# Block-diagonal softmax weights in the attention pass: per-half gate factors and one full-width Pool multiply per group

A Trainium2 kernel in raw Bass, reviewed for correctness before it was run.

## The reference

~~~python
import numpy as np
import jax
import jax.numpy as jnp
def _softmax(x, axis=-1):
    return jax.nn.softmax(x, axis=axis)
def _gelu(x):
    return jax.nn.gelu(x, approximate=True)
def _silu(x):
    return jax.nn.silu(x)
def _sigmoid(x):
    return jax.nn.sigmoid(x)
def _layernorm(x, axis=-1, eps=1e-05):
    m = jnp.mean(x, axis=axis, keepdims=True)
    v = jnp.var(x, axis=axis, keepdims=True)
    return (x - m) / jnp.sqrt(v + eps)
def _scatter_add(tgt, idx, src, axis=0):
    return tgt.at[idx].add(src)
def _segment_sum(src, seg, n):
    return jax.ops.segment_sum(src, seg, n)
kernel_name = 'mk_flamingo_gated_d1_seqx_r8_543a25'
def setup_inputs(seed: int=0):
    np.random.seed(seed)
    _w = jnp.asarray
    def _rec_inputs():
        import jax
        import jax.numpy as jnp
        _rk = jax.random.key(seed)
        x = 7.22e-05 + 1 * jax.random.normal(jax.random.fold_in(_rk, 1), (128, 64, 128), jnp.float32)
        _lenS = 64 - jax.random.randint(jax.random.fold_in(_rk, 7), (128,), 0, max(1, 64 // 4) + 1, jnp.int32)
        _lenS2 = 64 - jax.random.randint(jax.random.fold_in(_rk, 8), (128,), 0, max(1, 64 // 4) + 1, jnp.int32)
        _ctx_1024P = jax.random.normal(jax.random.fold_in(_rk, 11), (128, 16, 128), jnp.float32)
        _ctx_1024c = jax.random.dirichlet(jax.random.fold_in(_rk, 511), 0.3 * jnp.ones((16,), jnp.float32), (128, 64))
        _ctx_1024t = jnp.einsum('bsk,bkd->bsd', _ctx_1024c, _ctx_1024P)
        _ctx_1024t = _ctx_1024t * jax.lax.rsqrt(jnp.mean(jnp.square(_ctx_1024t)) + 1e-12) * 0.953939
        ctx_1024 = 4.13588e-05 + 0.999923 * (_ctx_1024t + 0.3 * jax.random.normal(jax.random.fold_in(_rk, 611), (128, 64, 128), jnp.float32))
        _validS = jnp.arange(64)[None, :] < _lenS[:, None]
        _validS2 = jnp.arange(64)[None, :] < _lenS2[:, None]
        _causal = jnp.tril(jnp.ones((64, 64), dtype=bool))
        mask_BxSxS2_bk1 = jnp.broadcast_to(_validS2[:, None, :], (128, 64, 64))
        _g = jax.random.normal(jax.random.fold_in(_rk, 9001), (2, 1), jnp.float32)
        _g = jnp.sign(_g) * jnp.maximum(jnp.abs(_g), 1.0) + (_g == 0) * 1.0
        g_xattn = _g[0]
        g_ffn = _g[1]
        return (x, ctx_1024, mask_BxSxS2_bk1, g_xattn, g_ffn)
    x, ctx_1024, mask_BxSxS2_bk1, g_xattn, g_ffn = _rec_inputs()
    def _L0_xattn_setup():
        import jax, jax.numpy as jnp
        import numpy as np
        DIM_IN, DIM_Q, DIM_V = (128, 128, 128)
        B, S = (4, 256)
        NEG_INF = 1000000000.0
        key = jax.random.key(seed)
        ks = jax.random.split(key, 11)
        c_q = (6.0 / (DIM_IN + DIM_Q)) ** 0.5
        c_v = (6.0 / (DIM_IN + DIM_V)) ** 0.5
        b_bound = 1.0 / np.sqrt(DIM_IN)
        return {'query': jax.random.normal(ks[0], (B, S, DIM_IN), jnp.float32), 'key': jax.random.normal(ks[1], (B, S, DIM_IN), jnp.float32), 'value': jax.random.normal(ks[2], (B, S, DIM_IN), jnp.float32), 'mask': jax.random.randint(ks[3], (B, S, S), 0, 2).astype(bool), 'Wq': jax.random.uniform(ks[4], (DIM_Q, DIM_IN), jnp.float32, -c_q, c_q), 'bq': jax.random.uniform(ks[5], (DIM_Q,), jnp.float32, -b_bound, b_bound), 'Wk': jax.random.uniform(ks[6], (DIM_Q, DIM_IN), jnp.float32, -c_q, c_q), 'bk': jax.random.uniform(ks[7], (DIM_Q,), jnp.float32, -b_bound, b_bound), 'Wv': jax.random.uniform(ks[8], (DIM_V, DIM_IN), jnp.float32, -c_v, c_v), 'bv': jax.random.uniform(ks[9], (DIM_V,), jnp.float32, -b_bound, b_bound)}
    _L0_xattn_all = _L0_xattn_setup()
    _L0_xattn_in = {k: v for k, v in _L0_xattn_all.items() if k in ('Wq', 'bq', 'Wk', 'bk', 'Wv', 'bv')}
    del _L0_xattn_all
    def _L0_ffn_setup():
        import jax, jax.numpy as jnp
        import numpy as np
        NUM_EXPERTS = 8
        TOP_K = 2
        ROUTE_SCALE = 1.0
        DIM = 128
        HID = 128
        B, S = (2, 512)
        key = jax.random.key(seed)
        ks = jax.random.split(key, 9)
        sc = 0.05
        return {'x': jax.random.normal(ks[0], (B, S, DIM), dtype=jnp.float32), 'gate_w': jax.random.normal(ks[1], (NUM_EXPERTS, DIM), dtype=jnp.float32) * sc, 'w1': jax.random.normal(ks[2], (NUM_EXPERTS, HID, DIM), dtype=jnp.float32) * sc, 'w2': jax.random.normal(ks[3], (NUM_EXPERTS, DIM, HID), dtype=jnp.float32) * sc, 'w3': jax.random.normal(ks[4], (NUM_EXPERTS, HID, DIM), dtype=jnp.float32) * sc, 'sw1': jax.random.normal(ks[5], (HID, DIM), dtype=jnp.float32) * sc, 'sw2': jax.random.normal(ks[6], (DIM, HID), dtype=jnp.float32) * sc, 'sw3': jax.random.normal(ks[7], (HID, DIM), dtype=jnp.float32) * sc, 'expert_bias': jnp.zeros((NUM_EXPERTS,), dtype=jnp.float32)}
    _L0_ffn_all = _L0_ffn_setup()
    _L0_ffn_in = {k: v for k, v in _L0_ffn_all.items() if k in ('gate_w', 'w1', 'w2', 'w3', 'sw1', 'sw2', 'sw3', 'expert_bias')}
    del _L0_ffn_all
    return {'x': x, 'ctx_1024': ctx_1024, 'mask_BxSxS2_bk1': mask_BxSxS2_bk1, 'g_xattn': g_xattn, 'g_ffn': g_ffn, 'L0_xattn_Wq': _L0_xattn_in['Wq'], 'L0_xattn_bq': _L0_xattn_in['bq'], 'L0_xattn_Wk': _L0_xattn_in['Wk'], 'L0_xattn_bk': _L0_xattn_in['bk'], 'L0_xattn_Wv': _L0_xattn_in['Wv'], 'L0_xattn_bv': _L0_xattn_in['bv'], 'L0_ffn_gate_w': _L0_ffn_in['gate_w'], 'L0_ffn_w1': _L0_ffn_in['w1'], 'L0_ffn_w2': _L0_ffn_in['w2'], 'L0_ffn_w3': _L0_ffn_in['w3'], 'L0_ffn_sw1': _L0_ffn_in['sw1'], 'L0_ffn_sw2': _L0_ffn_in['sw2'], 'L0_ffn_sw3': _L0_ffn_in['sw3'], 'L0_ffn_expert_bias': _L0_ffn_in['expert_bias']}
def reference(x, ctx_1024, mask_BxSxS2_bk1, g_xattn, g_ffn, L0_xattn_Wq, L0_xattn_bq, L0_xattn_Wk, L0_xattn_bk, L0_xattn_Wv, L0_xattn_bv, L0_ffn_gate_w, L0_ffn_w1, L0_ffn_w2, L0_ffn_w3, L0_ffn_sw1, L0_ffn_sw2, L0_ffn_sw3, L0_ffn_expert_bias):
    import jax
    import jax.numpy as jnp
    def _L0_xattn_ref(query, key, value, mask, Wq, bq, Wk, bk, Wv, bv):
        import jax, jax.numpy as jnp
        import numpy as np
        DIM_IN, DIM_Q, DIM_V = (128, 128, 128)
        B, S = (4, 256)
        NEG_INF = 1000000000.0
        q = jnp.einsum('bsd,qd->bsq', query, Wq) + bq
        k = jnp.einsum('bsd,qd->bsq', key, Wk) + bk
        v = jnp.einsum('bsd,vd->bsv', value, Wv) + bv
        scale = 1.0 / jnp.sqrt(jnp.asarray(q.shape[-1], q.dtype))
        scores = jnp.einsum('bqd,bkd->bqk', q, k) * scale
        scores = jnp.where(mask, -NEG_INF, scores)
        affinity = jax.nn.softmax(scores, axis=-1)
        out = jnp.einsum('bqk,bkv->bqv', affinity, v)
        return out
    def _L0_ffn_ref(x, gate_w, w1, w2, w3, sw1, sw2, sw3, expert_bias):
        import jax, jax.numpy as jnp
        import numpy as np
        NUM_EXPERTS = 8
        TOP_K = 2
        ROUTE_SCALE = 1.0
        DIM = 128
        HID = 128
        B, S = (2, 512)
        bs, slen, dim = x.shape
        xf = x.reshape(-1, dim)
        scores = jax.nn.sigmoid((xf @ gate_w.T).astype(jnp.float32))
        _, sel = jax.lax.top_k(scores + expert_bias[None, :], TOP_K)
        top_scores = jnp.take_along_axis(scores, sel, axis=1) * ROUTE_SCALE
        flat_sel = sel.reshape(-1)
        order = jnp.argsort(flat_sel, stable=True)
        scores_sorted = top_scores.reshape(-1)[order]
        tok_idx = order // TOP_K
        expert_ids = flat_sel[order]
        routed = xf[tok_idx]
        routed = (routed.astype(jnp.float32) * scores_sorted[:, None]).astype(x.dtype)
        out_r = jnp.zeros_like(routed)
        for e in range(NUM_EXPERTS):
            m = (expert_ids == e)[:, None]
            h = jax.nn.silu(routed @ w1[e].T) * (routed @ w3[e].T)
            out_r = out_r + jnp.where(m, h @ w2[e].T, jnp.zeros((), routed.dtype))
        shared = jax.nn.silu(xf @ sw1.T) * (xf @ sw3.T) @ sw2.T
        out_r = (out_r.astype(jnp.float32) * scores_sorted[:, None]).astype(x.dtype)
        out = shared.at[tok_idx].add(out_r)
        return out.reshape(bs, slen, dim)
    x = x + jnp.tanh(g_xattn[0]) * _L0_xattn_ref(_layernorm(x, axis=-1), ctx_1024, ctx_1024, mask_BxSxS2_bk1, L0_xattn_Wq, L0_xattn_bq, L0_xattn_Wk, L0_xattn_bk, L0_xattn_Wv, L0_xattn_bv)
    x = x + jnp.tanh(g_ffn[0]) * _L0_ffn_ref(_layernorm(x, axis=-1), L0_ffn_gate_w, L0_ffn_w1, L0_ffn_w2, L0_ffn_w3, L0_ffn_sw1, L0_ffn_sw2, L0_ffn_sw3, L0_ffn_expert_bias)
    return x
_drawn_inputs = setup_inputs
def setup_inputs(seed=0):
    import zlib
    import numpy as np
    out = dict(_drawn_inputs(seed))
    spreads = {'L0_ffn_expert_bias': (0.0, 0.345)}
    factors = {'L0_xattn_bq': 5.395, 'L0_xattn_bk': 64.0, 'L0_ffn_gate_w': 3.495}
    for name, (base, spread) in spreads.items():
        noise = np.random.default_rng([zlib.crc32(name.encode()), seed]).standard_normal(out[name].shape)
        drawn = base * np.exp(spread * noise) if base else spread * noise
        out[name] = jnp.asarray(drawn.astype(out[name].dtype))
    for name, factor in factors.items():
        out[name] = (out[name] * factor).astype(out[name].dtype)
    return out
~~~

## The kernel before

This version failed with a data race:

~~~text
RaceCondition: Serialization hazard (Pool instruction with Q7 core 4 reading SBUF partitions 64-79 then Pool instruction with Q7 core 0 reading SBUF partitions 64-79): the earlier instruction is Pool instruction #26 and engine Pool is only synchronized with Pool instructions through #25 when the current instruction issues; two Q7 cores both reading, or both writing, the same 16 SBUF partitions at the same time can corrupt data and hang the Pool engine (seen on trn2 hardware). Make the Pool engine wait for the earlier instruction's completion before it issues the current one.
Earlier instruction:
I-7592 :  PL TensorTensor wait:S[ctx_hi_made]>=3 out=[dt.float32r@ctx_lo_set:[[1024, 128], [1, 512]]] in=[dt.float32@ctx_in_set+1024:[[1536, 128], [1, 512]], dt.float32@ctx_hi_set:[[1024, 128], [1, 512]]] op=AluOpType.subtract  update:S[ctx_lo_made]++1
Current instruction:
I-7596 :  PL TensorTensor out=[dt.float32@diag_set+65600:[[1024, 64], [128, 4], [1, 64]]] in=[dt.float32@probs_set+32768:[[512, 64], [1, 256]], dt.float32@row_scale_set+512:[[8, 64], [1, 4], [0, 64]]] op=AluOpType.mult  update:S[diag_made]++1
~~~

~~~python
from contextlib import ExitStack
import numpy as np
import concourse.bass as bass
from concourse import mybir
F32 = mybir.dt.float32
F32R = mybir.dt.float32r
U8 = mybir.dt.uint8
ALU = mybir.AluOpType
ACT = mybir.ActivationFunctionType
X = mybir.AxisListType.X
P = 128
BATCHES, SEQ, DIM = 128, 64, 128
EXPERTS, TOP_K = 8, 2
TOKENS = BATCHES * SEQ
TILE = P
TILES = 4
GROUP = TILES * TILE
GROUPS = TOKENS // GROUP
PAIR = TILE // SEQ
HALVES = 2
PER_HALF = EXPERTS // HALVES
SHARED = EXPERTS
SHARED_COLS = 2 * DIM + EXPERTS
EPS = 1e-5
SCALE = float(np.float32(1.0) / np.sqrt(np.float32(DIM)))
MASKED = -1e9 / SCALE
W13 = 0
W2 = W13 + 2 * EXPERTS * DIM
WSH = W2 + EXPERTS * DIM
WSH2 = WSH + SHARED_COLS
WCOLS = WSH2 + DIM
class Queue:
    def __init__(self):
        self.steps = []
        self.seen = {}
    def wait(self, *marks):
        for sem, value in marks:
            if self.seen.get(id(sem), 0) < value:
                self.seen[id(sem)] = value
                self.steps.append(lambda eng, s=sem, v=value: eng.wait_ge(s.handle, v))
    def do(self, instruction):
        self.steps.append(instruction)
    def make(self, sem, instruction, by=1):
        sem.value += by
        self.steps.append(lambda eng: instruction(eng).then_inc(sem.handle, by))
        return (sem, sem.value)
    def play(self, eng):
        for step in self.steps:
            step(eng)
class Counter:
    def __init__(self, handle):
        self.handle = handle
        self.value = 0
class Slot:
    def __init__(self, ap):
        self.ap = ap
        self.readers = []
def build(nc, x, ctx_t, mask, w_qkv, b_qk, bv_row, bias_row, gates, w_moe, out):
    stack = ExitStack()
    with stack:
        def sb(name, shape, dt=F32):
            return stack.enter_context(nc.sbuf_tensor(name, shape, dt))
        def sem(name):
            return Counter(stack.enter_context(nc.semaphore(name)))
        def ring(name, n, shape, dt=F32):
            whole = sb(name, [P, n] + shape, dt)
            return [Slot(whole[:, i]) for i in range(n)]
        rows = sb("rows", [P, GROUPS * TILES, DIM])
        ctx_in = ring("ctx_in", 3, [GROUP])
        ctx_hi, ctx_lo = ring("ctx_hi", 2, [GROUP], F32R), ring("ctx_lo", 2, [GROUP], F32R)
        normed = ring("normed", 2, [TILES, DIM])
        nT_hi, nT_lo = ring("nT_hi", 2, [GROUP], F32R), ring("nT_lo", 2, [GROUP], F32R)
        qT, kT = ring("qT", 2, [GROUP]), ring("kT", 2, [GROUP])
        vals = ring("vals", 2, [TILES, DIM])
        scores = ring("scores", 2, [TILES, SEQ])
        probs = ring("probs", 2, [TILES, SEQ])
        diag = ring("diag", 2, [TILES, TILE])
        diagT = ring("diagT", 2, [TILES, TILE])
        y_sb = ring("y_sb", 1, [GROUP])
        act = ring("act", 3, [PER_HALF, DIM])
        hid = ring("hid", 4, [PER_HALF, DIM])
        raw = sb("raw", [P, WCOLS])
        w_hi, w_lo = sb("w_hi", [P, WCOLS], F32R), sb("w_lo", [P, WCOLS], F32R)
        hT_hi, hT_lo = sb("hT_hi", [P, EXPERTS + 2, GROUP], F32R), sb("hT_lo", [P, EXPERTS + 2, GROUP], F32R)
        qkv_raw = sb("qkv_raw", [P, 3 * DIM])
        qkv_hi, qkv_lo = sb("qkv_hi", [P, 3 * DIM], F32R), sb("qkv_lo", [P, 3 * DIM], F32R)
        bqk = sb("bqk", [P, 2])
        bv_all = sb("bv_all", [P, DIM])
        bias_all = sb("bias_all", [P, EXPERTS])
        gate_in, gate_t = sb("gate_in", [P, 2]), sb("gate_t", [P, 2])
        mask_sb = sb("mask_sb", [P, GROUPS * TILES, SEQ], U8)
        keep = sb("keep", [P, GROUPS * TILES, SEQ], U8)
        ident = sb("ident", [P, P])
        lower, upper = sb("lower", [P, TILES, EXPERTS, EXPERTS]), sb("upper", [P, TILES, EXPERTS, EXPERTS])
        neg_half = sb("neg_half", [P, TILES])
        stats = ring("stats", 2, [TILES, 6])
        moments = ring("moments", 2, [TILES, 2])
        var_eps, rstd = ring("var_eps", 2, [TILES]), ring("rstd", 2, [TILES])
        row_max, row_sum, row_inv = ring("row_max", 2, [TILES]), ring("row_sum", 2, [TILES]), ring("row_inv", 2, [TILES])
        row_scale = ring("row_scale", 2, [TILES])
        th = ring("th", 2, [TILES, EXPERTS])
        sig = ring("sig", 2, [TILES, EXPERTS])
        ranked = ring("ranked", 2, [TILES, EXPERTS])
        over, least = ring("over", 2, [TILES, EXPERTS, EXPERTS]), ring("least", 2, [TILES, EXPERTS, EXPERTS])
        rank, chosen = ring("rank", 2, [TILES, EXPERTS]), ring("chosen", 2, [TILES, EXPERTS])
        s1, s2 = ring("s1", 2, [TILES, EXPERTS]), ring("s2", 2, [TILES, EXPERTS])
        banks = [Slot(stack.enter_context(nc.psum_tensor(f"bank{i}", [P, GROUP], F32))[:, :]) for i in range(8)]
        x_in = [sem(f"x_in{g}") for g in range(GROUPS)]
        ctx_come = [sem(f"ctx_come{i}") for i in range(3)]
        small_in, mask_in, w_in, qkv_in, gates_in = (sem(n) for n in ("small_in", "mask_in", "w_in", "qkv_in", "gates_in"))
        ident_made, tri_made, half_made, zero_made, fill_made = (
            sem(n) for n in ("ident_made", "tri_made", "half_made", "zero_made", "fill_made"))
        keep_made, tanh_g, qkv_split_hi, qkv_split_lo, w_split_hi, w_split_lo = (
            sem(n) for n in ("keep_made", "tanh_g", "qkv_split_hi", "qkv_split_lo", "w_split_hi", "w_split_lo"))
        stats_made, moments_made, eps_added, rstd_made, normed_made = (
            sem(n) for n in ("stats_made", "moments_made", "eps_added", "rstd_made", "normed_made"))
        ctx_hi_made, ctx_lo_made = sem("ctx_hi_made"), sem("ctx_lo_made")
        nT_done, nT_hi_made, nT_lo_made = sem("nT_done"), sem("nT_hi_made"), sem("nT_lo_made")
        k_done, v_done, q_done = sem("k_done"), sem("v_done"), sem("q_done")
        k_made, v_made, q_made = sem("k_made"), sem("v_made"), sem("q_made")
        scores_done, scores_made, max_made, shifted, exp_made = (
            sem(n) for n in ("scores_done", "scores_made", "max_made", "shifted", "exp_made"))
        sum_made, inv_made, scale_made, diag_made = (sem(n) for n in ("sum_made", "inv_made", "scale_made", "diag_made"))
        diagT_done, diagT_made, attn_done, rows_made = (
            sem(n) for n in ("diagT_done", "diagT_made", "attn_done", "rows_made"))
        up_done, gate_done, act_made, prod_made, hid_made = (
            sem(n) for n in ("up_done", "gate_done", "act_made", "prod_made", "hid_made"))
        sh_done, sh_act_made, th_made, sh_hid_made = (sem(n) for n in ("sh_done", "sh_act_made", "th_made", "sh_hid_made"))
        sig_made, ranked_made, over_made, least_made, tie_made, rank_made, chosen_made, s1_made, s2_made = (
            sem(n) for n in ("sig_made", "ranked_made", "over_made", "least_made", "tie_made", "rank_made",
                             "chosen_made", "s1_made", "s2_made"))
        hT_done, hT_hi_made, hT_lo_made = sem("hT_done"), sem("hT_hi_made"), sem("hT_lo_made")
        y_done, y_made, yT_done, result_made = sem("y_done"), sem("y_made"), sem("yT_done"), sem("result_made")
        stored = sem("stored")
        sp, pe, dve, act_q, pool = Queue(), Queue(), Queue(), Queue(), Queue()
        row_of = lambda g: rows[:, TILES * g:TILES * (g + 1), :]
        x_tiles = x.rearrange("(t p) d -> p t d", p=P)
        out_tiles = out.rearrange("(t p) d -> p t d", p=P)
        x_there, ctx_there = {}, {}
        def load_x(g):
            x_there[g] = sp.make(x_in[g], lambda e: e.dma_start(row_of(g), x_tiles[:, TILES * g:TILES * (g + 1), :]), 16)
        def load_ctx(g):
            slot = ctx_in[g % 3]
            sp.wait(*slot.readers)
            ctx_there[g] = sp.make(ctx_come[g % 3], lambda e: e.dma_start(slot.ap, ctx_t[:, g * GROUP:(g + 1) * GROUP]), 16)
        load_x(0)
        load_ctx(0)
        qkv_there = sp.make(qkv_in, lambda e: e.dma_start(qkv_raw[:, :], w_qkv), 16)
        sp.make(small_in, lambda e: e.dma_start(bqk[:, :], b_qk), 16)
        sp.make(small_in, lambda e: e.dma_start(bv_all[:, :], bv_row.to_broadcast([P, DIM])), 16)
        small_there = sp.make(small_in, lambda e: e.dma_start(bias_all[:, :], bias_row.to_broadcast([P, EXPERTS])), 16)
        gates_there = sp.make(gates_in, lambda e: e.dma_start(gate_in[:, :], gates.to_broadcast([P, 2])), 16)
        load_x(1)
        load_ctx(1)
        mask_there = sp.make(mask_in, lambda e: e.dma_start(mask_sb[:, :, :], mask), 16)
        w_there = sp.make(w_in, lambda e: e.dma_start(raw[:, :], w_moe), 16)
        zeroed = pool.make(ident_made, lambda e: e.memset(ident[:, :], 0.0))
        pool.wait(zeroed)
        ident_there = pool.make(ident_made, lambda e: e.affine_select(
            out=ident[:, :], in_=ident[:, :], compare_op=ALU.not_equal, fill=1.0, base=0, pattern=[[-1, P]],
            channel_multiplier=1))
        half_there = pool.make(half_made, lambda e: e.memset(neg_half[:, :], -0.5))
        for slot in diag:
            diag_zeroed = pool.make(zero_made, lambda e, s=slot: e.memset(s.ap, 0.0))
        tri_made_ones = [pool.make(tri_made, lambda e, t=t: e.memset(t[:, :, :, :], 1.0)) for t in (lower, upper)]
        pool.wait(*tri_made_ones)
        for t, sign in ((lower, 1), (upper, -1)):
            tri_there = pool.make(tri_made, lambda e, t=t, sign=sign: e.affine_select(
                out=t[:, :, :, :], in_=t[:, :, :, :], compare_op=ALU.is_gt, fill=0.0, base=0,
                pattern=[[0, TILES], [sign, EXPERTS], [-sign, EXPERTS]], channel_multiplier=0))
        act_q.wait(gates_there)
        tanh_there = act_q.make(tanh_g, lambda e: e.activation(gate_t[:, :], gate_in[:, :], ACT.Tanh))
        def split(hi_queue, lo_queue, there, src, hi, lo, hi_sem, lo_sem):
            hi_queue.wait(*there)
            if hi_queue is act_q:
                hi_there = hi_queue.make(hi_sem, lambda e: e.activation(hi, src, ACT.Copy))
            else:
                hi_there = hi_queue.make(hi_sem, lambda e: e.tensor_copy(hi, src))
            lo_queue.wait(hi_there)
            lo_there = lo_queue.make(lo_sem, lambda e: e.tensor_tensor(lo, src, hi.bitcast(F32), ALU.subtract))
            return hi_there, lo_there
        qkv_split = split(dve, dve, [qkv_there], qkv_raw[:, :], qkv_hi[:, :], qkv_lo[:, :], qkv_split_hi, qkv_split_lo)
        def passes(w_pair, m_pair, out_ap, first=True, last=True):
            order = ((w_pair[0], m_pair[0]), (w_pair[0], m_pair[1]), (w_pair[1], m_pair[0]))
            return [lambda e, w=w, m=m, a=(first and n == 0), b=(last and n == 2): e.matmul(out_ap, w, m, start=a, stop=b)
                    for n, (w, m) in enumerate(order)]
        def run(queue, instructions, sem_=None):
            for ins in instructions[:-1]:
                queue.do(ins)
            if sem_ is None:
                queue.do(instructions[-1])
                return None
            return queue.make(sem_, instructions[-1])
        rstd_there, moments_there, normed_there = {}, {}, {}
        def norm_stats(n, g, rows_there):
            st, mo, ve, rs = (r[n % 2] for r in (stats, moments, var_eps, rstd))
            dve.wait(*rows_there)
            src = row_of(g)
            for t in range(TILES):
                made = dve.make(stats_made, lambda e, t=t: e.bn_stats(st.ap[:, t, :], src[:, t, :]))
            dve.wait(made)
            dve.wait(*mo.readers)
            for t in range(TILES):
                moments_there[n] = dve.make(moments_made, lambda e, t=t: e.bn_aggr(mo.ap[:, t, :], st.ap[:, t, :]))
            pool.wait(moments_there[n], half_there)
            pool.wait(*rs.readers)
            eps_there = pool.make(eps_added, lambda e: e.tensor_scalar(ve.ap, mo.ap[:, :, 1], EPS, None, ALU.add))
            pool.wait(eps_there)
            rstd_there[n] = pool.make(rstd_made, lambda e: e.tensor_tensor(rs.ap, ve.ap, neg_half[:, :], ALU.pow))
        def norm_apply(n, g):
            dst, mo, rs = normed[n % 2], moments[n % 2], rstd[n % 2]
            dve.wait(rstd_there[n])
            dve.wait(*dst.readers)
            src = row_of(g)
            for t in range(TILES):
                normed_there[n] = dve.make(normed_made, lambda e, t=t: e.tensor_scalar(
                    dst.ap[:, t, :], src[:, t, :], mo.ap[:, t, 0:1], rs.ap[:, t:t + 1], ALU.subtract, ALU.mult))
            mo.readers = rs.readers = [normed_there[n]]
        nT_turned = {}
        def norm_turn(n, bank):
            src = normed[n % 2]
            pe.wait(normed_there[n], ident_there)
            pe.wait(*bank.readers)
            nT_turned[n] = run(pe, [lambda e, t=t: e.transpose(bank.ap[:, t * TILE:(t + 1) * TILE], src.ap[:, t, :], ident[:, :])
                                    for t in range(TILES)], nT_done)
            src.readers = [nT_turned[n]]
        nT_there = {}
        def norm_split(n, bank):
            hi, lo = nT_hi[n % 2], nT_lo[n % 2]
            act_q.wait(*hi.readers)
            dve.wait(*lo.readers)
            nT_there[n] = split(act_q, dve, [nT_turned[n]], bank.ap, hi.ap, lo.ap, nT_hi_made, nT_lo_made)
            bank.readers = [nT_there[n][1]]
        nT_bank, q_bank, k_bank, v_bank, s_bank, dT_bank, at_bank = banks[:7]
        ctx_split, q_there, k_there, v_there, exp_there = {}, {}, {}, {}, {}
        scale_there, diag_there, diagT_there, rows_there = {}, {}, {}, {}
        def split_ctx(g):
            hi, lo, src = ctx_hi[g % 2], ctx_lo[g % 2], ctx_in[g % 3]
            act_q.wait(*hi.readers)
            pool.wait(*lo.readers)
            ctx_split[g] = split(act_q, pool, [ctx_there[g]], src.ap, hi.ap, lo.ap, ctx_hi_made, ctx_lo_made)
            src.readers = [ctx_split[g][1]]
        def project_kv(g):
            hi, lo = ctx_hi[g % 2], ctx_lo[g % 2]
            pe.wait(*qkv_split, *ctx_split[g])
            pe.wait(*k_bank.readers)
            w = (qkv_hi[:, DIM:2 * DIM], qkv_lo[:, DIM:2 * DIM])
            k_ready = run(pe, passes(w, (hi.ap, lo.ap), k_bank.ap), k_done)
            pe.wait(*v_bank.readers)
            w = (qkv_hi[:, 2 * DIM:], qkv_lo[:, 2 * DIM:])
            steps = []
            for t in range(TILES):
                at = slice(t * TILE, (t + 1) * TILE)
                steps += passes((hi.ap[:, at], lo.ap[:, at]), w, v_bank.ap[:, t * DIM:(t + 1) * DIM])
            v_ready = run(pe, steps, v_done)
            hi.readers = lo.readers = [v_ready]
            k, v = kT[g % 2], vals[g % 2]
            act_q.wait(k_ready, small_there)
            act_q.wait(*k.readers)
            k_there[g] = act_q.make(k_made, lambda e: e.activation(k.ap, k_bank.ap, ACT.Identity, bias=bqk[:, 1:2]))
            k_bank.readers = [k_there[g]]
            dve.wait(v_ready, small_there)
            dve.wait(*v.readers)
            v_there[g] = dve.make(v_made, lambda e: e.tensor_tensor(
                v.ap, v_bank.ap.rearrange("p (t d) -> p t d", t=TILES),
                bv_all[:, :].unsqueeze(1).to_broadcast([P, TILES, DIM]), ALU.add))
            v_bank.readers = [v_there[g]]
        def project_q(g):
            hi, lo, q = nT_hi[g % 2], nT_lo[g % 2], qT[g % 2]
            pe.wait(*nT_there[g])
            pe.wait(*q_bank.readers)
            q_ready = run(pe, passes((qkv_hi[:, :DIM], qkv_lo[:, :DIM]), (hi.ap, lo.ap), q_bank.ap), q_done)
            hi.readers = lo.readers = [q_ready]
            act_q.wait(q_ready)
            act_q.wait(*q.readers)
            q_there[g] = act_q.make(q_made, lambda e: e.activation(q.ap, q_bank.ap, ACT.Identity, bias=bqk[:, 0:1]))
            q_bank.readers = [q_there[g]]
        max_there, scores_ready = {}, {}
        def make_scores(g):
            q, k = qT[g % 2], kT[g % 2]
            pe.wait(q_there[g], k_there[g])
            pe.wait(*s_bank.readers)
            steps = []
            for t in range(TILES):
                for b in range(PAIR):
                    at = slice(t * TILE + b * SEQ, t * TILE + (b + 1) * SEQ)
                    steps.append(lambda e, at=at, t=t, b=b: e.matmul(
                        s_bank.ap[b * SEQ:(b + 1) * SEQ, t * SEQ:(t + 1) * SEQ], q.ap[:, at], k.ap[:, at],
                        start=True, stop=True))
            scores_ready[g] = run(pe, steps, scores_done)
            q.readers = k.readers = [scores_ready[g]]
        def mask_scores(g):
            sc, mx = scores[g % 2], row_max[g % 2]
            kept = keep[:, TILES * g:TILES * (g + 1), :]
            pool.wait(*sc.readers)
            filled = pool.make(fill_made, lambda e: e.memset(sc.ap, MASKED))
            dve.wait(mask_there)
            keep_there = dve.make(keep_made, lambda e: e.tensor_scalar(
                kept, mask_sb[:, TILES * g:TILES * (g + 1), :], 0.0, None, ALU.is_equal))
            dve.wait(scores_ready[g], filled, keep_there)
            made = dve.make(scores_made, lambda e: e.copy_predicated(
                sc.ap, kept, s_bank.ap[:, :TILES * SEQ].rearrange("p (t k) -> p t k", t=TILES)))
            s_bank.readers = [made]
            dve.wait(made)
            dve.wait(*mx.readers)
            max_there[g] = dve.make(max_made, lambda e: e.reduce_max(mx.ap, sc.ap, X))
            pool.wait(max_there[g])
            off = pool.make(shifted, lambda e: e.tensor_tensor(
                sc.ap, sc.ap, mx.ap.unsqueeze(2).to_broadcast([P, TILES, SEQ]), ALU.subtract))
            mx.readers = [off]
            pr = probs[g % 2]
            act_q.wait(off)
            act_q.wait(*pr.readers)
            exp_there[g] = act_q.make(exp_made, lambda e: e.activation(pr.ap, sc.ap, ACT.Exp, scale=SCALE))
            sc.readers = [exp_there[g]]
        def normalise(g):
            pr, sm, iv, rs, dg = probs[g % 2], row_sum[g % 2], row_inv[g % 2], row_scale[g % 2], diag[g % 2]
            dve.wait(exp_there[g])
            dve.wait(*iv.readers)
            summed = dve.make(sum_made, lambda e: e.reduce_sum(sm.ap, pr.ap, X))
            dve.wait(summed)
            inverted = dve.make(inv_made, lambda e: e.reciprocal(iv.ap, sm.ap))
            dve.wait(inverted, tanh_there)
            dve.wait(*rs.readers)
            scale_there[g] = dve.make(scale_made, lambda e: e.tensor_scalar(rs.ap, iv.ap, gate_t[:, 0:1], None, ALU.mult))
            iv.readers = [scale_there[g]]
            pool.wait(scale_there[g], diag_zeroed)
            pool.wait(*dg.readers)
            for b in range(PAIR):
                at = slice(b * SEQ, (b + 1) * SEQ)
                diag_there[g] = pool.make(diag_made, lambda e, at=at: e.tensor_tensor(
                    dg.ap[at, :, at], pr.ap[at], rs.ap[at].unsqueeze(2).to_broadcast([SEQ, TILES, SEQ]), ALU.mult))
            pr.readers = rs.readers = [diag_there[g]]
        def turn_probs(g):
            dg, dt = diag[g % 2], diagT[g % 2]
            pe.wait(diag_there[g])
            pe.wait(*dT_bank.readers)
            turned = run(pe, [lambda e, t=t: e.transpose(dT_bank.ap[:, t * TILE:(t + 1) * TILE], dg.ap[:, t, :], ident[:, :])
                              for t in range(TILES)], diagT_done)
            dg.readers = [turned]
            act_q.wait(turned)
            act_q.wait(*dt.readers)
            diagT_there[g] = act_q.make(diagT_made, lambda e: e.activation(
                dt.ap, dT_bank.ap.rearrange("p (t c) -> p t c", t=TILES), ACT.Copy))
            dT_bank.readers = [diagT_there[g]]
        def attend(g):
            dt, v = diagT[g % 2], vals[g % 2]
            pe.wait(diagT_there[g], v_there[g])
            pe.wait(*at_bank.readers)
            attended = run(pe, [lambda e, t=t: e.matmul(at_bank.ap[:, t * DIM:(t + 1) * DIM], dt.ap[:, t, :], v.ap[:, t, :],
                                                        start=True, stop=True) for t in range(TILES)], attn_done)
            dt.readers = v.readers = [attended]
            dve.wait(attended, normed_there[g])
            rows_there[g] = dve.make(rows_made, lambda e: e.tensor_tensor(
                row_of(g), row_of(g), at_bank.ap.rearrange("p (t d) -> p t d", t=TILES), ALU.add))
            at_bank.readers = [rows_there[g]]
        w_split = {}
        def split_weights(c):
            at = slice(c * GROUP, min((c + 1) * GROUP, WCOLS))
            w_split[c] = split(act_q, pool, [w_there], raw[:, at], w_hi[:, at], w_lo[:, at], w_split_hi, w_split_lo)
        for s in range(GROUPS + 3):
            now, last, before, oldest = s, s - 1, s - 2, s - 3
            has = lambda g: 0 <= g < GROUPS
            if s + 2 < GROUPS:
                load_x(s + 2)
                load_ctx(s + 2)
            if has(now):
                norm_stats(now, now, [x_there[now]])
            if has(last):
                norm_turn(last, nT_bank)
                norm_split(last, nT_bank)
            if has(oldest):
                turn_probs(oldest)
            if has(before):
                make_scores(before)
                mask_scores(before)
            if has(now):
                norm_apply(now, now)
                split_ctx(now)
            if has(last):
                project_kv(last)
            if has(before):
                normalise(before)
            if has(last):
                project_q(last)
            if has(oldest):
                attend(oldest)
            if 1 <= s and (s - 1) * GROUP < WCOLS:
                split_weights(s - 1)
        up_banks, gate_banks, hT_banks, y_bank, side_bank = banks[0:2], banks[2:4], banks[4:6], banks[6], banks[7]
        all_weights = [m for pair in w_split.values() for m in pair]
        units = 0
        th_there, sh_act_there, s1_there, s2_there, sh_hid_there = {}, {}, {}, {}, {}
        hid_count = 0
        def shared_layer1(g, pair):
            nonlocal units
            n = GROUPS + g
            hi, lo = nT_hi[n % 2], nT_lo[n % 2]
            u = units
            units += 1
            pe.wait(*nT_there[n], *all_weights)
            ac, hd = act[act_turn(g, pair)], sh_hid[g % 2]
            for i in range(2):
                t = 2 * pair + i
                bank = (up_banks, gate_banks)[i][u % 2]
                at = slice(t * TILE, (t + 1) * TILE)
                out_ap = bank.ap[:, :SHARED_COLS]
                pe.wait(*bank.readers)
                w = slice(WSH, WSH + SHARED_COLS)
                ready = run(pe, passes((hi.ap[:, at], lo.ap[:, at]), (w_hi[:, w], w_lo[:, w]), out_ap), sh_done)
                act_q.wait(ready)
                act_q.wait(*ac.readers)
                if t == 0:
                    act_q.wait(*th[g % 2].readers)
                th_there[g] = act_q.make(th_made, lambda e, bank=bank, t=t: e.activation(
                    th[g % 2].ap[:, t, :], bank.ap[:, 2 * DIM:SHARED_COLS], ACT.Tanh, scale=0.5))
                silu = act_q.make(sh_act_made, lambda e, bank=bank, i=i: e.activation(
                    ac.ap[:, i, :], bank.ap[:, :DIM], ACT.Silu))
                dve.wait(silu)
                if t == 0:
                    dve.wait(*hd.readers)
                sh_hid_there[g] = dve.make(sh_hid_made, lambda e, bank=bank, i=i, t=t: e.tensor_tensor(
                    hd.ap[:, t, :], ac.ap[:, i, :], bank.ap[:, DIM:2 * DIM], ALU.mult))
                bank.readers = [sh_hid_there[g]]
            ac.readers = [sh_hid_there[g]]
        turns = 0
        def act_turn(*_):
            nonlocal turns
            turns += 1
            return (turns - 1) % 3
        sh_hid = ring("sh_hid", 2, [TILES, DIM])
        def route(g):
            i = g % 2
            dve.wait(th_there[g])
            dve.wait(*sig[i].readers)
            a = dve.make(sig_made, lambda e: e.tensor_scalar(sig[i].ap, th[i].ap, 0.5, 0.5, ALU.mult, ALU.add))
            th[i].readers = [a]
            dve.wait(a, small_there)
            b = dve.make(ranked_made, lambda e: e.tensor_tensor(
                ranked[i].ap, sig[i].ap, bias_all[:, :].unsqueeze(1).to_broadcast([P, TILES, EXPERTS]), ALU.add))
            dve.wait(b)
            full = [P, TILES, EXPERTS, EXPERTS]
            other, own = ranked[i].ap.unsqueeze(2).to_broadcast(full), ranked[i].ap.unsqueeze(3).to_broadcast(full)
            dve.wait(*over[i].readers)
            c = dve.make(over_made, lambda e: e.tensor_tensor(over[i].ap, other, own, ALU.is_gt))
            d = dve.make(least_made, lambda e: e.tensor_tensor(least[i].ap, other, own, ALU.is_ge))
            pool.wait(c, d, tri_there)
            f = pool.make(tie_made, lambda e: e.tensor_tensor(over[i].ap, over[i].ap, upper[:, :, :, :], ALU.mult))
            h = pool.make(tie_made, lambda e: e.tensor_tensor(least[i].ap, least[i].ap, lower[:, :, :, :], ALU.mult))
            pool.wait(f, h)
            k = pool.make(tie_made, lambda e: e.tensor_tensor(over[i].ap, over[i].ap, least[i].ap, ALU.add))
            dve.wait(k)
            r = dve.make(rank_made, lambda e: e.reduce_sum(rank[i].ap, over[i].ap, X))
            over[i].readers = [r]
            dve.wait(r)
            ch = dve.make(chosen_made, lambda e: e.tensor_scalar(chosen[i].ap, rank[i].ap, float(TOP_K), None, ALU.is_lt))
            dve.wait(ch)
            dve.wait(*s1[i].readers)
            s1_there[g] = dve.make(s1_made, lambda e: e.tensor_tensor(s1[i].ap, chosen[i].ap, sig[i].ap, ALU.mult))
            sig[i].readers = [s1_there[g]]
            dve.wait(s1_there[g])
            dve.wait(*s2[i].readers)
            s2_there[g] = dve.make(s2_made, lambda e: e.tensor_tensor(s2[i].ap, s1[i].ap, s1[i].ap, ALU.mult))
        hid_there = {}
        def layer1(g, u):
            nonlocal units, hid_count
            t, half = u // HALVES, u % HALVES
            n = GROUPS + g
            hi, lo = nT_hi[n % 2], nT_lo[n % 2]
            at = slice(t * TILE, (t + 1) * TILE)
            up, gt = up_banks[units % 2], gate_banks[units % 2]
            units += 1
            pe.wait(*nT_there[n], *all_weights)
            ready = []
            for m, (bank, made) in enumerate(((up, up_done), (gt, gate_done))):
                c = W13 + (half * 2 + m) * PER_HALF * DIM
                w = slice(c, c + PER_HALF * DIM)
                pe.wait(*bank.readers)
                ready.append(run(pe, passes((hi.ap[:, at], lo.ap[:, at]), (w_hi[:, w], w_lo[:, w]), bank.ap), made))
            if u == TILES * HALVES - 1:
                hi.readers = lo.readers = [ready[1]]
            ac, hd = act[act_turn()], hid[hid_count % 4]
            hid_count += 1
            act_q.wait(ready[0], s1_there[g])
            act_q.wait(*ac.readers)
            for j in range(PER_HALF):
                e_ = half * PER_HALF + j
                silu = act_q.make(act_made, lambda e, j=j, e_=e_: e.activation(
                    ac.ap[:, j, :], up.ap[:, j * DIM:(j + 1) * DIM], ACT.Silu, scale=s1[g % 2].ap[:, t, e_:e_ + 1]))
            up.readers = [silu]
            s1[g % 2].readers = [silu]
            dve.wait(silu, ready[1])
            dve.wait(*hd.readers)
            prod = dve.make(prod_made, lambda e: e.tensor_tensor(
                hd.ap, ac.ap, gt.ap.rearrange("p (j d) -> p j d", j=PER_HALF), ALU.mult))
            ac.readers = gt.readers = [prod]
            pool.wait(prod, s2_there[g])
            es = slice(half * PER_HALF, (half + 1) * PER_HALF)
            hid_there[g, u] = pool.make(hid_made, lambda e: e.tensor_tensor(
                hd.ap, hd.ap, s2[g % 2].ap[:, t, es].unsqueeze(2).to_broadcast([P, PER_HALF, DIM]), ALU.mult))
            s2[g % 2].readers = [hid_there[g, u]]
            waiting.append((hd, hid_there[g, u], slice(half * PER_HALF, (half + 1) * PER_HALF), at, g))
        waiting, turned_count = [], 0
        hT_there = {}
        y_ready = {}
        def turn_hidden():
            nonlocal turned_count
            hd, there, slots, at, g = waiting.pop(0)
            bank = hT_banks[turned_count % 2]
            turned_count += 1
            pe.wait(there)
            pe.wait(*bank.readers)
            turned = run(pe, [lambda e, j=j: e.transpose(bank.ap[:, j * TILE:(j + 1) * TILE], hd.ap[:, j, :], ident[:, :])
                              for j in range(4)], hT_done)
            hd.readers = [turned]
            if at is None:
                hi, lo, src = hT_hi[:, slots, :], hT_lo[:, slots, :], bank.ap
                free = y_ready.get(g - 2)
            else:
                hi, lo, src = hT_hi[:, slots, at], hT_lo[:, slots, at], bank.ap.rearrange("p (j c) -> p j c", j=PER_HALF)
                free = y_ready.get(g - 1)
            if free:
                act_q.wait(free)
                dve.wait(free)
            pair = split(act_q, dve, [turned], src, hi, lo, hT_hi_made, hT_lo_made)
            bank.readers = [pair[1]]
            hT_there[g] = pair
        yT_there = {}
        def layer2(g):
            pe.wait(*hT_there[g])
            pe.wait(*y_bank.readers)
            steps = []
            order = [SHARED] + list(range(EXPERTS))
            for k, e_ in enumerate(order):
                c = WSH2 if e_ == SHARED else W2 + e_ * DIM
                slot = SHARED + g % 2 if e_ == SHARED else e_
                w = slice(c, c + DIM)
                steps += passes((w_hi[:, w], w_lo[:, w]), (hT_hi[:, slot, :], hT_lo[:, slot, :]), y_bank.ap,
                                first=(k == 0), last=(k == len(order) - 1))
            y_ready[g] = run(pe, steps, y_done)
            act_q.wait(y_ready[g], tanh_there)
            act_q.wait(*y_sb[0].readers)
            yT_there[g] = act_q.make(y_made, lambda e: e.activation(y_sb[0].ap, y_bank.ap, ACT.Copy, scale=gate_t[:, 1:2]))
            y_bank.readers = [yT_there[g]]
        def finish(g):
            pe.wait(yT_there[g])
            pe.wait(*side_bank.readers)
            turned = run(pe, [lambda e, t=t: e.transpose(side_bank.ap[:, t * DIM:(t + 1) * DIM],
                                                         y_sb[0].ap[:, t * TILE:(t + 1) * TILE], ident[:, :])
                              for t in range(TILES)], yT_done)
            y_sb[0].readers = [turned]
            dve.wait(turned, normed_there[GROUPS + g])
            made = dve.make(result_made, lambda e: e.tensor_tensor(
                row_of(g), row_of(g), side_bank.ap.rearrange("p (t d) -> p t d", t=TILES), ALU.add))
            side_bank.readers = [made]
            sp.wait(made)
            return sp.make(stored, lambda e: e.dma_start(out_tiles[:, TILES * g:TILES * (g + 1), :], row_of(g)), 16)
        def prepare(g, part):
            if g >= GROUPS:
                return
            n = GROUPS + g
            if part == 0:
                norm_stats(n, g, [rows_there[g]])
            elif part == 1:
                norm_apply(n, g)
            elif part == 2:
                norm_turn(n, side_bank)
                norm_split(n, side_bank)
            elif part == 3:
                shared_layer1(g, 0)
            elif part == 4:
                shared_layer1(g, 1)
                route(g)
                waiting.append((sh_hid[g % 2], sh_hid_there[g], SHARED + g % 2, None, g))
        for part in range(5):
            prepare(0, part)
        for g in range(GROUPS):
            for u in range(TILES * HALVES):
                layer1(g, u)
                if u == 2 and g:
                    layer2(g - 1)
                if u == 3 and g:
                    finish(g - 1)
                if u >= 1:
                    prepare(g + 1, u - 1)
                while len(waiting) > 2:
                    turn_hidden()
        while waiting:
            turn_hidden()
        layer2(GROUPS - 1)
        all_stored = finish(GROUPS - 1)
        sp.wait(all_stored)
        block = stack.enter_context(nc.Block())
        block.sync(sp.play)
        block.tensor(pe.play)
        block.vector(dve.play)
        block.scalar(act_q.play)
        block.gpsimd(pool.play)
def kernel(**inputs):
    import concourse.bacc as bacc
    from concourse.bass_utils import run_bass_kernel_spmd
    a = {k: np.asarray(v) for k, v in inputs.items()}
    down = lambda w: w.transpose(2, 0, 1)
    w1, w3 = (down(a[f"L0_ffn_w{i}"]).reshape(DIM, HALVES, PER_HALF * DIM) for i in (1, 3))
    w13 = np.stack([w1, w3], axis=2).reshape(DIM, -1)
    w_moe = np.concatenate([w13, down(a["L0_ffn_w2"]).reshape(DIM, -1), a["L0_ffn_sw1"].T, a["L0_ffn_sw3"].T,
                            a["L0_ffn_gate_w"].T, a["L0_ffn_sw2"].T], axis=1)
    arrays = {
        "x": a["x"].reshape(TOKENS, DIM),
        "ctx_t": a["ctx_1024"].reshape(TOKENS, DIM).T,
        "mask": a["mask_BxSxS2_bk1"].reshape(TOKENS // TILE, TILE, SEQ).transpose(1, 0, 2),
        "w_qkv": np.concatenate([a[f"L0_xattn_W{n}"].T for n in "qkv"], axis=1),
        "b_qk": np.stack([a["L0_xattn_bq"], a["L0_xattn_bk"]], axis=1),
        "bv_row": a["L0_xattn_bv"].reshape(1, DIM),
        "bias_row": a["L0_ffn_expert_bias"].reshape(1, EXPERTS),
        "gates": np.stack([a["g_xattn"], a["g_ffn"]], axis=1),
        "w_moe": w_moe,
    }
    arrays = {k: np.ascontiguousarray(v) for k, v in arrays.items()}
    nc = bacc.Bacc("TRN2", target_bir_lowering=False, num_devices=1)
    aps = [nc.dram_tensor(k, v.shape, mybir.dt.from_np(v.dtype), kind="ExternalInput").ap() for k, v in arrays.items()]
    out = nc.dram_tensor("out", (TOKENS, DIM), F32, kind="ExternalOutput").ap()
    build(nc, *aps, out)
    r = run_bass_kernel_spmd(nc, [arrays], core_ids=[0])
    return r.results[0]["out"].reshape(BATCHES, SEQ, DIM)
~~~

## The change

The change removes the Pool instructions that start at partition 64, so each Pool core stays on its own partitions. A per-partition selector `own_half` is built once and multiplied by the tanh gate into `gate_own`. Each group's row scale then carries one factor per half, which is zero for the half that is not the row's own. A single 128-partition multiply writes the whole block-diagonal tile, zeros included, so the initial clearing of `diag` is no longer needed.

~~~diff
--- before.py
+++ after.py
@@ -91,14 +91,15 @@
         mask_sb = sb("mask_sb", [P, GROUPS * TILES, SEQ], U8)
         keep = sb("keep", [P, GROUPS * TILES, SEQ], U8)
         ident = sb("ident", [P, P])
         lower, upper = sb("lower", [P, TILES, EXPERTS, EXPERTS]), sb("upper", [P, TILES, EXPERTS, EXPERTS])
+        own_half, gate_own = sb("own_half", [P, PAIR]), sb("gate_own", [P, PAIR])
         neg_half = sb("neg_half", [P, TILES])
         stats = ring("stats", 2, [TILES, 6])
         moments = ring("moments", 2, [TILES, 2])
         var_eps, rstd = ring("var_eps", 2, [TILES]), ring("rstd", 2, [TILES])
         row_max, row_sum, row_inv = ring("row_max", 2, [TILES]), ring("row_sum", 2, [TILES]), ring("row_inv", 2, [TILES])
-        row_scale = ring("row_scale", 2, [TILES])
+        row_scale = ring("row_scale", 2, [TILES, PAIR])
         th = ring("th", 2, [TILES, EXPERTS])
         sig = ring("sig", 2, [TILES, EXPERTS])
         ranked = ring("ranked", 2, [TILES, EXPERTS])
         over, least = ring("over", 2, [TILES, EXPERTS, EXPERTS]), ring("least", 2, [TILES, EXPERTS, EXPERTS])
@@ -107,12 +108,12 @@
         banks = [Slot(stack.enter_context(nc.psum_tensor(f"bank{i}", [P, GROUP], F32))[:, :]) for i in range(8)]
         x_in = [sem(f"x_in{g}") for g in range(GROUPS)]
         ctx_come = [sem(f"ctx_come{i}") for i in range(3)]
         small_in, mask_in, w_in, qkv_in, gates_in = (sem(n) for n in ("small_in", "mask_in", "w_in", "qkv_in", "gates_in"))
-        ident_made, tri_made, half_made, zero_made, fill_made = (
-            sem(n) for n in ("ident_made", "tri_made", "half_made", "zero_made", "fill_made"))
-        keep_made, tanh_g, qkv_split_hi, qkv_split_lo, w_split_hi, w_split_lo = (
-            sem(n) for n in ("keep_made", "tanh_g", "qkv_split_hi", "qkv_split_lo", "w_split_hi", "w_split_lo"))
+        ident_made, tri_made, half_made, own_made, fill_made = (
+            sem(n) for n in ("ident_made", "tri_made", "half_made", "own_made", "fill_made"))
+        keep_made, tanh_g, gate_own_made, qkv_split_hi, qkv_split_lo, w_split_hi, w_split_lo = (
+            sem(n) for n in ("keep_made", "tanh_g", "gate_own_made", "qkv_split_hi", "qkv_split_lo", "w_split_hi", "w_split_lo"))
         stats_made, moments_made, eps_added, rstd_made, normed_made = (
             sem(n) for n in ("stats_made", "moments_made", "eps_added", "rstd_made", "normed_made"))
         ctx_hi_made, ctx_lo_made = sem("ctx_hi_made"), sem("ctx_lo_made")
         nT_done, nT_hi_made, nT_lo_made = sem("nT_done"), sem("nT_hi_made"), sem("nT_lo_made")
@@ -159,18 +160,25 @@
         ident_there = pool.make(ident_made, lambda e: e.affine_select(
             out=ident[:, :], in_=ident[:, :], compare_op=ALU.not_equal, fill=1.0, base=0, pattern=[[-1, P]],
             channel_multiplier=1))
         half_there = pool.make(half_made, lambda e: e.memset(neg_half[:, :], -0.5))
-        for slot in diag:
-            diag_zeroed = pool.make(zero_made, lambda e, s=slot: e.memset(s.ap, 0.0))
+        half_ones = pool.make(own_made, lambda e: e.memset(own_half[:, :], 1.0))
+        pool.wait(half_ones)
+        for b, (base, step) in enumerate(((SEQ - 1, -1), (-SEQ, 1))):
+            own_there = pool.make(own_made, lambda e, b=b, base=base, step=step: e.affine_select(
+                out=own_half[:, b:b + 1], in_=own_half[:, b:b + 1], compare_op=ALU.is_ge, fill=0.0, base=base,
+                pattern=[[0, 1]], channel_multiplier=step))
         tri_made_ones = [pool.make(tri_made, lambda e, t=t: e.memset(t[:, :, :, :], 1.0)) for t in (lower, upper)]
         pool.wait(*tri_made_ones)
         for t, sign in ((lower, 1), (upper, -1)):
             tri_there = pool.make(tri_made, lambda e, t=t, sign=sign: e.affine_select(
                 out=t[:, :, :, :], in_=t[:, :, :, :], compare_op=ALU.is_gt, fill=0.0, base=0,
                 pattern=[[0, TILES], [sign, EXPERTS], [-sign, EXPERTS]], channel_multiplier=0))
         act_q.wait(gates_there)
         tanh_there = act_q.make(tanh_g, lambda e: e.activation(gate_t[:, :], gate_in[:, :], ACT.Tanh))
+        dve.wait(tanh_there, own_there)
+        gate_own_there = dve.make(gate_own_made, lambda e: e.tensor_scalar(
+            gate_own[:, :], own_half[:, :], gate_t[:, 0:1], None, ALU.mult))
         def split(hi_queue, lo_queue, there, src, hi, lo, hi_sem, lo_sem):
             hi_queue.wait(*there)
             if hi_queue is act_q:
                 hi_there = hi_queue.make(hi_sem, lambda e: e.activation(hi, src, ACT.Copy))
@@ -319,18 +327,20 @@
             dve.wait(*iv.readers)
             summed = dve.make(sum_made, lambda e: e.reduce_sum(sm.ap, pr.ap, X))
             dve.wait(summed)
             inverted = dve.make(inv_made, lambda e: e.reciprocal(iv.ap, sm.ap))
-            dve.wait(inverted, tanh_there)
+            dve.wait(inverted, gate_own_there)
             dve.wait(*rs.readers)
-            scale_there[g] = dve.make(scale_made, lambda e: e.tensor_scalar(rs.ap, iv.ap, gate_t[:, 0:1], None, ALU.mult))
+            full = [P, TILES, PAIR]
+            scale_there[g] = dve.make(scale_made, lambda e: e.tensor_tensor(
+                rs.ap, iv.ap.unsqueeze(2).to_broadcast(full), gate_own[:, :].unsqueeze(1).to_broadcast(full), ALU.mult))
             iv.readers = [scale_there[g]]
-            pool.wait(scale_there[g], diag_zeroed)
+            pool.wait(scale_there[g])
             pool.wait(*dg.readers)
-            for b in range(PAIR):
-                at = slice(b * SEQ, (b + 1) * SEQ)
-                diag_there[g] = pool.make(diag_made, lambda e, at=at: e.tensor_tensor(
-                    dg.ap[at, :, at], pr.ap[at], rs.ap[at].unsqueeze(2).to_broadcast([SEQ, TILES, SEQ]), ALU.mult))
+            full4 = [P, TILES, PAIR, SEQ]
+            diag_there[g] = pool.make(diag_made, lambda e: e.tensor_tensor(
+                dg.ap.rearrange("p t (b k) -> p t b k", b=PAIR), pr.ap.unsqueeze(2).to_broadcast(full4),
+                rs.ap.unsqueeze(3).to_broadcast(full4), ALU.mult))
             pr.readers = rs.readers = [diag_there[g]]
         def turn_probs(g):
             dg, dt = diag[g % 2], diagT[g % 2]
             pe.wait(diag_there[g])
~~~

## The check

The check is the build for the chip, then a run in the instruction-level simulator with its race detector on. The run must end, and the outputs must be finite and agree with the reference within bounds. The ways it can end:

A. it passes
B. a data race: two accesses to the same memory (SBUF, PSUM or DRAM) that nothing orders, a PSUM bank conflict among them
C. a semaphore race: a wait that different increments can meet, or an increment or clear that is not ordered with a wait and can change what the wait sees
D. deadlock or hang: instructions wait on each other for ever, whether the build finds the cycle, the simulator stops, or the run times out
E. NaN or inf turns up in an output or on the way
F. wrong values: finite, but they differ from the reference by more than the check allows
G. a read of memory that was never written or still holds another tile's data, or an access out of bounds
H. the build refuses the kernel: no space, an operand or instruction that the hardware rules do not allow, or a check of the builder such as low-precision accumulation
I. the chip stops the program with an error

## The review, before the run

**The changed lines**

- Selector: the first column keeps 1.0 where 63 - p >= 0, the second where p - 64 >= 0. Both selects follow `pool.wait(half_ones)`. `own_made` reaches 3, and DVE waits for 3. Safe.
- `gate_own`: DVE waits for the tanh and the selector. Neither depends on DVE, so this early wait cannot close a cycle.
- `row_scale` is now [4, 2]. Both broadcasts have shape [P, 4, 2], and `rs.readers` still covers reuse. Safe.
- The diag multiply writes 4 x 2 x 64 = 512 columns on all partitions, so dropping the memset leaves nothing unwritten. Off-half entries are a finite exp times zero. Three free dimensions match the `other`/`own` broadcasts in `route`, which already built.
- Pool cores: every Pool operand now spans 128 partitions. The Trainium skill's GPSIMD Engine Reference gives core k its own 16 partitions in that case, so the earlier hazard is closed.
- Space: by hand count about 209,300 bytes per partition, under the roughly 208 KiB usable. The change adds under 100 bytes.

**Rings in the attention loop**

The earlier run stopped in `normalise(0)` at s = 2, so `attend` has never been exercised. Each ring whose reuse is guarded by its list of readers needs its last reader recorded before the next writer is queued.

- `normed`, `nT_hi`/`nT_lo`, `ctx_hi`/`ctx_lo`: the reader of g is queued one step after g is written, and the writer of g+2 comes later. Safe.
- `kT`, `qT`: written at step g+1, read by `make_scores(g)` at g+2, rewritten at g+3. Safe.
- `scores`, `probs`, `diag`, `diagT`: the reader is queued before the next writer of the slot. Safe.
- `ctx_in`: three slots, and the reload waits for the Pool subtract, which itself waited for the ACT copy. Safe.
- PSUM banks: each has a reader mark waited on before reuse. In the splits DVE waits for ACT, so the two never read one bank together.

**`vals` is the exception, and the place that deserves the least trust**

It is `ring("vals", 2, [TILES, DIM])`. `project_kv(g)` writes slot g % 2 at step g+1. `attend(g)` reads it at step g+3. `project_kv(g+2)` also runs at step g+3, on the same slot, and the loop queues `project_kv(last)` before `attend(oldest)`.

Take s = 3, with last = 2 and oldest = 0, both on `vals[0]`:

1. `project_kv(2)` queues `dve.wait(v_ready, small_there)` and `dve.wait(*v.readers)`. `v.readers` is still empty, because `attend(0)` has not been queued. DVE may therefore write group 2's values once `v_done` reaches 3.
2. PE next queues `project_q(2)`, then `attend(0)` with `pe.wait(diagT_there[g], v_there[g])`. `v_there[0]` means `v_made` >= 1. PE has already waited for 2 through `v_bank.readers`, so this adds nothing.
3. The write to `vals[0]` is the increment that takes `v_made` to 3. PE waits for that only in `project_kv(3)`, a step later. `attended` for group 0 is not waited on by DVE until after its write, at `rows_there[0]`.

The DVE write and the PE read of `vals[0]` are thus unordered in both directions. Whichever comes first in time, the detector sees two accesses with no path between them. If DVE wins, group 0's probabilities also multiply group 2's values. The pattern repeats up to g = 13. Three slots, or queueing `attend(oldest)` before `project_kv(last)`, would close it.

**Numerics and the second pass**

Masked fill, all-masked rows, tie order in the ranking and s1/s2 scaling agree with the reference on reading. Near ties in top-k carry a small risk. A semaphore race looks unlikely: DMA waits use full totals, and `ctx_come` has one transfer in flight per semaphore.

A 2%, B 93%, C 0.5%, D 0.5%, E 0.5%, F 1.5%, G 0.5%, H 1%, I 0.5%

Forecast: B.

## The result

The version failed with a data race.

~~~text
RaceCondition: Single-core race (core 0)
WRITE(vals) without proper synchronization with prior op READ(vals) which is PE instruction #87, but this WRITE is only synchronized with PE instructions through #83.
Prior Instruction I-252 :  PE Matmult wait:S[diagT_made]>=1 out=[dt.float32@bank6_set:[[512, 128], [1, 128]]] in=[dt.float32@vals_set:[[1024, 128], [1, 128]], dt.float32@diagT_set:[[1024, 128], [1, 128]]] start_tensor_calc=True stop_tensor_calc=True tile_size=(128, 128) tile_position=(0, 0) 
Current Instruction I-3827 : DVE TensorTensor wait:S[v_done]>=3 out=[dt.float32@vals_set:[[1024, 128], [1, 512]]] in=[dt.float32@bank3_set:[[512, 128], [1, 512]], dt.float32@bv_all_set:[[128, 128], [0, 4], [1, 128]]] op=AluOpType.add  update:S[v_made]++1
~~~

## The repair

A later version passed the same check. Against the failing version:

~~~diff
--- before.py
+++ after.py
@@ -71,7 +71,7 @@
         normed = ring("normed", 2, [TILES, DIM])
         nT_hi, nT_lo = ring("nT_hi", 2, [GROUP], F32R), ring("nT_lo", 2, [GROUP], F32R)
         qT, kT = ring("qT", 2, [GROUP]), ring("kT", 2, [GROUP])
-        vals = ring("vals", 2, [TILES, DIM])
+        vals = ring("vals", 3, [TILES, DIM])
         scores = ring("scores", 2, [TILES, SEQ])
         probs = ring("probs", 2, [TILES, SEQ])
         diag = ring("diag", 2, [TILES, TILE])
@@ -262,7 +262,7 @@
                 steps += passes((hi.ap[:, at], lo.ap[:, at]), w, v_bank.ap[:, t * DIM:(t + 1) * DIM])
             v_ready = run(pe, steps, v_done)
             hi.readers = lo.readers = [v_ready]
-            k, v = kT[g % 2], vals[g % 2]
+            k, v = kT[g % 2], vals[g % 3]
             act_q.wait(k_ready, small_there)
             act_q.wait(*k.readers)
             k_there[g] = act_q.make(k_made, lambda e: e.activation(k.ap, k_bank.ap, ACT.Identity, bias=bqk[:, 1:2]))
@@ -354,7 +354,7 @@
                 dt.ap, dT_bank.ap.rearrange("p (t c) -> p t c", t=TILES), ACT.Copy))
             dT_bank.readers = [diagT_there[g]]
         def attend(g):
-            dt, v = diagT[g % 2], vals[g % 2]
+            dt, v = diagT[g % 2], vals[g % 3]
             pe.wait(diagT_there[g], v_there[g])
             pe.wait(*at_bank.readers)
             attended = run(pe, [lambda e, t=t: e.matmul(at_bank.ap[:, t * DIM:(t + 1) * DIM], dt.ap[:, t, :], v.ap[:, t, :],
~~~

## Which parts matter

Each of these was run through the same check:

- only the part of the repair at lines 74 to 74 (from `vals = ring("vals", 2, [TILES, DIM])`) of the failing version: failed with a data race, as before
- only the part of the repair at lines 265 to 265 (from `k, v = kT[g % 2], vals[g % 2]`) of the failing version: was refused by the build ("IndexError: list index out of range /   line 633, in kernel: build(nc, *aps, out) /   line 391, in build: project_kv(last)")
- only the part of the repair at lines 357 to 357 (from `dt, v = diagT[g % 2], vals[g % 2]`) of the failing version: was refused by the build ("IndexError: list index out of range /   line 633, in kernel: build(nc, *aps, out) /   line 397, in build: attend(oldest)")
- the repair without its part at lines 74 to 74 (from `vals = ring("vals", 2, [TILES, DIM])`) of the failing version: was refused by the build ("IndexError: list index out of range /   line 633, in kernel: build(nc, *aps, out) /   line 391, in build: project_kv(last)")
- the repair without its part at lines 265 to 265 (from `k, v = kT[g % 2], vals[g % 2]`) of the failing version: failed with a data race, as before
- the repair without its part at lines 357 to 357 (from `dt, v = diagT[g % 2], vals[g % 2]`) of the failing version: failed with a data race, as before

## Why

**The cause.** The ring `vals = ring("vals", 2, [TILES, DIM])` has one slot too few for the distance between its writer and its reader. `project_kv(g)` writes slot g % 2 at loop step g + 1, and `attend(g)` reads it at step g + 3. `project_kv(g + 2)` also belongs to step g + 3, uses the same slot, and is queued first: the loop calls `project_kv(last)` before `attend(oldest)`.

The guard in `project_kv` is `dve.wait(*v.readers)`. It can only wait for readers already recorded. The reader is recorded by `dt.readers = v.readers = [attended]` inside `attend`, and `attend(g)` has not yet been called at that point: the list is empty at steps 3 and 4 and later holds only the mark of `attend(g - 2)`.

**How the message comes about.** At step 3, `project_kv(2)` and `attend(0)` share `vals[0]`. The reported write carries `wait:S[v_done]>=3`, the third `v_done` increment, so it is `project_kv(2)`. The reported read carries `wait:S[diagT_made]>=1` and writes the first 128 columns of bank 6, so it is the first matmul of `attend(0)`.

The PE numbers agree, counting matmuls and transposes in code order:

- Step 1: 4 (`norm_turn`) + 15 (`project_kv`) + 3 (`project_q`) = 22.
- Step 2: 4 + 8 (`make_scores`) + 15 + 3 = 30, so 52 in all.
- Step 3: 4 (`norm_turn`), 4 (`turn_probs`), 8 (`make_scores`) and 15 (`project_kv(2)`) bring the count to 83.
- `project_q(2)` is #84 to #86, and `attend(0)` starts at #87.

Waiting for the third `v_done` orders the DVE write after PE #83, exactly "only synchronized with PE instructions through #83". The read is #87. DVE waits for `attended` only at the `rows_made` add, which is behind this write in its own queue.

The other direction is open too. Before #87, PE has waited for `v_made` no further than 2, through `v_bank.readers`, and this write raises it to 3.

**What removes it.** The repair makes the ring three slots deep and indexes it with `g % 3` in both functions. The next writer of the slot that `attend(g)` reads is then `project_kv(g + 3)` at step g + 4. By then `attend(g)` has recorded its mark, and DVE has already waited for it at its row add. The write therefore follows the read, which is a cure and not a silenced check. The extra slot costs 2,048 bytes per partition, and the repaired version built.

**All three lines are needed, as the partial runs show.**

- The larger ring alone still races, since both indices remain `g % 2`.
- Without the ring line, or with only one index line, slot 2 does not exist and the build stops with the `IndexError`.
- Without the line in `project_kv`, the writer still uses `g % 2`. By slot arithmetic `project_kv(2)` again writes slot 0 while `attend(0)` reads it.
- Without the line in `attend`, the reader uses the wrong slot for g = 2. By slot arithmetic the first unordered pair is `project_kv(6)` with `attend(4)`, at step 7 on slot 0. The message of that run is not printed.

**What has nothing to do with it.** The selector, `gate_own`, the wider `row_scale` and the single diag multiply do not touch `vals`. The faulty lines stand unchanged in the earlier version, whose run stopped first at the Pool hazard in `normalise(0)`, at step 2. In this run that hazard was not reported, and the repaired version keeps these lines and passes.

**Not settled.** Calling `attend(oldest)` before `project_kv(last)` with two slots should also order the pair, but it was not run. The detector stopped at the first pair, so the later pairs up to `attend(13)` and `project_kv(15)` follow from the code alone.

## On a chip

It could do harm: nothing in the code orders the DVE write against the PE read, and the Trainium skill's "Trainium Architecture — The Big Picture" says that the engines run in parallel, synchronize only through semaphores, and that unsynchronized access to the same memory is a real hazard. If DVE wins, some or all tiles of group g multiply its probabilities by group g + 2's values, giving finite wrong results; in the simulated run the reported read came first, and no chip run is shown.

## The review in hindsight

The review named the failing pair and chose the right letter. The deciding step was comparing, for each ring, when the reader is recorded with when the next writer is queued: "`project_kv(g+2)` also runs at step g+3, on the same slot, and the loop queues `project_kv(last)` before `attend(oldest)`." It then noted that `v.readers` is still empty at s = 3, and checked the reverse direction through `v_made`. The tool's `v_done>=3` write and bank 6 read are exactly that pair.

It also looked past the changed lines, reasoning that the earlier run had stopped before `attend` was ever exercised.

The first suggested repair, three slots, is the one that passed; the suggested reordering was not run. One small inaccuracy had no effect: it says the readers of `nT_hi`/`nT_lo` are queued one step after the write, while `project_q` follows `norm_split` in the same step.

## What to carry to other kernels

When reuse of a buffer is guarded by a list of readers that is filled while the program is being queued, check that each reader is queued before the next writer of its slot; an empty or old list waits for nothing useful. For each ring, compare the slot count with the distance in loop steps from write to last read, and where the two are equal, look at the call order within the step. After a change that clears an early failure, review the code behind that point as if it had never run. When a ring is deepened, change its size and every index together.
